# A change to a kernel

A Trainium2 kernel in raw Bass. Each change is traced through the code before it is run; then its result is given, and at the end why.

## The inputs

From the reference program:

~~~python
kernel_name = 'mk_xattn_ffn_d2_seqx_r4_4f4fe9'
~~~

The reference program's inputs, by name, type and shape:

~~~text
x: float32 [16, 256, 256]
ctx_1024: float32 [16, 256, 256]
L0_xattn_Wk: float32 [256, 256]
L0_xattn_Wv: float32 [256, 256]
L0_xattn_bv: float32 [256]
L0_xattn_Wq: float32 [256, 256]
L0_xattn_bq: float32 [256]
L0_xattn_Wo: float32 [256, 256]
L0_xattn_bo: float32 [256]
L0_ffn_ln_g: float32 [256]
L0_ffn_ln_b: float32 [256]
L0_ffn_wq: float32 [256, 256]
L0_ffn_wk: float32 [256, 256]
L0_ffn_wv: float32 [256, 256]
L0_ffn_wo: float32 [256, 256]
L0_ffn_gate_w: float32 [8, 256]
L0_ffn_w1: float32 [8, 256, 1024]
L0_ffn_b1: float32 [8, 1024]
L0_ffn_w2: float32 [8, 1024, 256]
L0_ffn_b2: float32 [8, 256]
L1_xattn_Wq: float32 [256, 256]
L1_xattn_bq: float32 [256]
L1_xattn_Wk: float32 [256, 256]
L1_xattn_bk: float32 [256]
L1_xattn_Wv: float32 [256, 256]
L1_xattn_bv: float32 [256]
L1_ffn_wq: float32 [256, 256]
L1_ffn_bq: float32 [256]
L1_ffn_wk: float32 [256, 256]
L1_ffn_bk: float32 [256]
L1_ffn_wv: float32 [256, 256]
L1_ffn_bv: float32 [256]
L1_ffn_wo: float32 [256, 256]
L1_ffn_bo: float32 [256]
L1_ffn_ln1_g: float32 [256]
L1_ffn_ln1_b: float32 [256]
L1_ffn_ln2_g: float32 [256]
L1_ffn_ln2_b: float32 [256]
L1_ffn_wr: float32 [256, 8]
L1_ffn_w1: float32 [8, 256, 1024]
L1_ffn_b1: float32 [8, 1024]
L1_ffn_w2: float32 [8, 1024, 256]
L1_ffn_b2: float32 [8, 256]
~~~

## The kernel

This version passes the check below. Parts that the changes do not touch are left out, as marked.

~~~python
from contextlib import ExitStack
from itertools import product as product_of
import concourse.bass as bass
from concourse import mybir
F32 = mybir.dt.float32
F32R = mybir.dt.float32r
I32 = mybir.dt.int32
ALU = mybir.AluOpType
ACT = mybir.ActivationFunctionType
AX = mybir.AxisListType.X
P = 128
EPS = 1e-5
SLOT = 32
PARTS = 3
MROW = PARTS * SLOT
C_MASK = {8: 0, 16: 4}
C_SEL, C_HALF, C_EPS, C_FIRST, C_BASE, C_TRI, C_IDENT, C_ALL = 8, 12, 16, 20, 28, 36, 164, 292
def now(eng, value):
    eng.compute_val(value)
    return value
# ... lines 21 to 24 left out
class Events:
    def __init__(self, sem, names):
        self.sem, self.names, self.done = sem, names.split(), []
    def start(self, eng):
        eng.sem_inc(self.sem, 1)
    def before(self, rnd):
        return rnd * len(self.names) + 1
    def at(self, rnd, name):
        return rnd * len(self.names) + self.names.index(name) + 2
    def tick(self, name):
        assert self.names[len(self.done) % len(self.names)] == name, (self.names, self.done, name)
        self.done.append(name)
        return self.sem, 1
class Heads:
    def __init__(self, name, width, D, sem):
        self.width = width
        self.nh = SLOT // width
        self.slots = D // SLOT
        self.pairs = self.nh // 2
        self.units = 2 * self.pairs
        self.heads = D // width
        self.groups = self.heads // 4
        self.scale = float(width) ** -0.5
# ... lines 48 to 52 left out
        self.rows = sem(f"{name}_rows")
        self.st = sem(f"{name}_st")
# ... lines 55 to 97 stand in the diff
    DC, FC = D // P, FD // P
    assert S == 2 * P and DC == 2 and FC == 8 and B % NE == 0
# ... lines 100 to 102 left out
    tok_d = scratch["tokens"].rearrange("(b t p) d -> b p t d", p=P, t=2)
    w1_d = a["L0_ffn_w1"].rearrange("e (c p) f -> e p c f", p=P)
    w2_d = a["L0_ffn_w2"].rearrange("e (f p) d -> e p f d", p=P)
    with ExitStack() as stack:
        def sb(name, shape, dt=F32):
            return stack.enter_context(nc.sbuf_tensor(name, shape, dt))
        def tile(name, dt=F32):
            return sb(name, [P, 2, D], dt)
        MA, WA, MC, WvC = tile("MA"), tile("WA"), tile("MC"), tile("WvC")
# ... lines 112 to 118 stand in the diff
        bqbk = sb("bqbk", [P, 1])
        X0, CX, XB, X1, X1c, Yc, X2, X3, XF, N, Y, YB = (
            tile(n) for n in ("X0", "CX", "XB", "X1", "X1c", "Yc", "X2", "X3", "XF", "N", "Y", "YB"))
# ... lines 122 to 129 stand in the diff
        st = sb("st", [P, 20])
        W1, W2, B2 = sb("W1", [P, DC, FD]), sb("W2", [P, FC, D]), sb("B2", [P, 1, D])
        HT = sb("HT", [P, FC, 2 * P])
        KS = HT[:, :, :].rearrange("p (c g) t -> p c g t", c=DC)
        KSs = HT
        QS = {8: sb("QS0", [P, 8, D], F32R), 16: sb("QS1", [P, 8, D], F32R)}
        KM = {8: sb("KM0", [P, 8, 4, D], F32R), 16: sb("KM1", [P, 8, 2, D], F32R)}
        MX, MH, MT = sb("MX", [P, 2, 2, 4]), sb("MH", [P, 2, 2, 4], F32R), sb("MT", [P, 2, 2, P])
        PT = sb("PT", [P, 8, 2, D])
        VA = {w: sb(f"VA{w}", [P, 2, D // w * (w + 1) + SLOT - w - 1]) for w in (8, 16)}
# ... lines 140 to 152 stand in the diff
        s_load, s_zero, s_cst, s_setpe, s_set = (sem(n) for n in ("s_load", "s_zero", "s_cst", "s_setpe", "s_set"))
        s_x, s_cxA, s_cxC, s_w, s_store = (sem(n) for n in ("s_x", "s_cxA", "s_cxC", "s_w", "s_store"))
        s_stack = {(s, w): sem(f"s_stack_{w}{s}") for s in "BD" for w in "kq"}
        STACKED = 16 * PARTS * 4
        h0, h1 = Heads("h0", 8, D, sem), Heads("h1", 16, D, sem)
        pe = {"A": Events(sem("pe_A"), "nT cxT qT s pT cT o"),
              "B1": Events(sem("pe_B1"), "nT k q v"), "HB": Events(sem("pe_HB"), "os0 os1 os2 os3"),
# ... lines 160 to 166 stand in the diff
               "C": Events(sem("dve_C"), "bn mv uw n cxT c0 c max mxs mxc nb z rs diag pT x"),
               "D1": Events(sem("dve_D1"), "bn mv uw y n kl ql v"), "HD": Events(sem("dve_HD"), "rh0 os0 rh1 os1"),
# ... lines 169 to 175 stand in the diff
        def wait(eng, table, part, rnd, name):
            eng.wait_ge(table[part].sem, table[part].at(rnd, name))
# ... lines 178 to 192 left out
        def _(sp):
# ... lines 194 to 202 left out
            def ready(table, part, rnd, name):
                value = now(sp, table[part].at(rnd, name))
                sp.wait_ge(s_cst, 1)
                sp.wait_ge(table[part].sem, value)
# ... lines 207 to 216 left out
            sp.sem_inc(s_store, 16)
            def stacks(part, s, width, b):
                for w, name, parts, heads_, rests_ in (("k", "kl", (0, 0, 1), KH, KL), ("q", "ql", (0, 1, 0), QH, QL)):
# ... lines 220 to 222 left out
                    for k, rest in enumerate(parts):
                        for g in range(4):
                            src = (rests_ if rest else heads_)[g * SLOT:(g + 1) * SLOT, :, :].bitcast(F32)
# ... lines 226 to 233 stand in the diff
                else:
                    ready(pe, "A", b, "cT")
                    load_cx(1, s_cxA)
                    ready(dve, "A", b, "n")
# ... lines 238 to 259 stand in the diff
                    load_cx(nb, s_cxA)
                    load_x(nb)
# ... lines 262 to 283 stand in the diff
            def ready(sem_, value):
                wait_first(g, (s_cst, 1), sem_, value)
# ... lines 286 to 292 left out
            def power(part, b):
                ready(dve[part].sem, dve[part].at(b, "uw"))
                g.tensor_tensor(rr[:, :], uw[:, :], cst[:, C_HALF:C_HALF + 4], ALU.pow).then_inc(*pool[part].tick("r"))
            g.wait_ge(s_load, NLOAD)
            g.wait_ge(s_set, NSET)
            for events in pool.values():
# ... lines 299 to 316 stand in the diff
                g.tensor_copy(X1c[:, :, :], X1[:, :, :]).then_inc(*pool["HB"].tick("x1"))
# ... lines 318 to 362 stand in the diff
            t.wait_ge(s_load, NLOAD)
            t.wait_ge(s_cst, 2)
            def turn(b, src):
                for c in range(2):
                    for r in range(2):
                        i = t.transpose(halves(b)[:, c, r * P:(r + 1) * P], src[:, r, c * P:(c + 1) * P], ident)
                return i
            def product(b, lhsT, rhs, m=2, last=True):
                for o in range(m):
# ... lines 372 to 378 stand in the diff
            turn(4, raw["WkC"]).then_inc(s_setpe, 1)
            product(5, raw["WqA"], raw["WkA"]).then_inc(s_setpe, 1)
            t.wait_ge(s_set, 4)
            product(6, raw["WvA"], nT).then_inc(s_setpe, 1)
# ... lines 383 to 391 stand in the diff
            i.then_inc(s_setpe, 1)
            for c in range(2):
                i = mm(bank[2][:, 0:D], col("L0_xattn_bv", c).broadcast_to([P, P]), nT[:, c, :], start=c == 0, stop=c == 1)
# ... lines 395 to 398 left out
            t.wait_ge(s_set, NSET)
            for events in pe.values():
                events.start(t)
            def heads(part, before, s, h, b):
# ... lines 403 to 447 left out
                for q in range(h.groups // 2):
                    half, r = divmod(q, 2)
                    if q == 0:
                        t.wait_ge(h.os, base["group"] + h.groups)
                    if q >= 2:
                        wait(t, dve, part, b, f"os{q - 2}")
                    for k in range(4):
                        x = t.transpose(bank[q % 2][:, k * P:(k + 1) * P], OS[:, 4 * half + k, r * P:(r + 1) * P], ident)
                    x.then_inc(*pe[part].tick(f"os{q}"))
                    if q == h.groups // 2 - 1:
# ... lines 458 to 469 stand in the diff
                t.wait_ge(s_cxA, b * 16 + 16)
                turn(7, CX).then_inc(*E.tick("cxT"))
                yield
                wait(t, act, "A", b, "nT")
                product(6, MA, nT).then_inc(*E.tick("qT"))
                yield
                wait(t, act, "A", b, "qT")
                wait(t, dve, "A", b, "cxT")
                product(7, qT, cxT).then_inc(*E.tick("s"))
                yield
                wait(t, act, "A", b, "exp")
                turn(6, PR).then_inc(*E.tick("pT"))
                yield
                wait(t, dve, "A", b, "pT")
                product(7, CX, pT).then_inc(*E.tick("cT"))
                yield
# ... lines 486 to 491 stand in the diff
                yield
                wait(t, act, "B1", b, "zT")
                product(7, wB["wk"], zT).then_inc(*E.tick("k"))
                product(6, wB["wq"], zT).then_inc(*E.tick("q"))
# ... lines 496 to 503 stand in the diff
                if isinstance(b, int) and b == 0:
                    wait(t, dve, "B1", 1, "v")
                else:
                    wait(t, dve, "D2", b - 1, "lg")
                turn(6, AO[8]).then_inc(*E.tick("aoT"))
                yield
                wait(t, dve, "B2", b, "aoT")
                product(7, AOT, wB["wo"]).then_inc(*E.tick("wo"))
                yield
                wait(t, dve, "B2", b, "xf")
                turn(6, XF).then_inc(*E.tick("xfT"))
                yield
                wait(t, dve, "B2", b, "xfT")
                t.wait_ge(s_w, b * 48 + 48)
                for k in range(4):
# ... lines 519 to 530 stand in the diff
                turn(6, N).then_inc(*E.tick("nT"))
                t.wait_ge(s_cxC, b * 16 + 16)
                turn(7, CX).then_inc(*E.tick("cxT"))
                yield
                wait(t, act, "C", b, "nT")
                product(6, MC, nT).then_inc(*E.tick("qT"))
                yield
                wait(t, pool, "C", b, "prT")
                wait(t, dve, "C", b, "cxT")
# ... lines 540 to 548 left out
                wait(t, dve, "C", b, "pT")
                for o in range(2):
                    for c in range(2):
                        mm(halves(6)[:, o, :], CX[:, c, o * P:(o + 1) * P], pT[:, c, :], start=c == 0, stop=False)
                    for r in range(2):
                        x = mm(halves(6)[:, o, r * P:(r + 1) * P], N[:, r, o * P:(o + 1) * P], diag[:, r, :], start=False, stop=r == 1)
                x.then_inc(*E.tick("cT"))
                yield
# ... lines 557 to 562 stand in the diff
                yield
                wait(t, act, "D1", b, "zT")
                product(6, wD["wk"], zT).then_inc(*E.tick("k"))
                product(7, wD["wq"], zT).then_inc(*E.tick("q"))
# ... lines 567 to 574 stand in the diff
                if last:
                    wait(t, dve, "D1", b, "v")
                else:
                    wait(t, dve, "B1", b + 2, "v")
# ... lines 579 to 589 stand in the diff
                    for c in range(2):
# ... lines 591 to 597 stand in the diff
            v.wait_ge(s_cst, 2)
            for w in VA:
                v.memset(VA[w][:, :, 0:D // w * (w + 1)].rearrange("p k (h d) -> p k h d", d=w + 1)[:, :, :, w:w + 1], 1.0)
                nh = SLOT // w
# ... lines 602 to 608 stand in the diff
                v.tensor_copy(dst[:, :, :], halves(b)).then_inc(s_set, 1)
            for n, (dst, b) in enumerate(((MA, 5), (WA, 6), (MC, 7))):
# ... lines 611 to 617 stand in the diff
            v.tensor_tensor(rowA[:, 0, :], bank[2][:, 0:D], rowA[:, 0, :], ALU.add).then_inc(s_set, 1)
            v.wait_ge(s_setpe, 11)
            v.tensor_copy(rowu[:, 0, :], bank[3][:, 0:D]).then_inc(s_set, 1)
            v.wait_ge(s_set, NSET)
# ... lines 622 to 639 left out
            def take(part, bnk, dst, b, name):
                wait(v, pe, part, b, name)
                v.tensor_copy(dst[:, :, :], halves(bnk)).then_inc(*dve[part].tick(name))
# ... lines 643 to 661 left out
            def heads(part, h, b):
                E, Q = dve[part], QS[h.width]
                base = {n: now(v, b * k) for n, k in dict(scored=h.slots * h.units, slot=h.slots).items()}
                for i, p in product_of(range(h.slots + 3), range(h.pairs)):
                    if i < h.slots:
                        for u in range(2 * p, 2 * p + 2):
                            r, pair = divmod(u, h.pairs)
                            n = i * h.units + u
                            v.wait_ge(h.scored, base["scored"] + (n + 1))
                            v.tensor_reduce(MX[:, i % 2, r, 2 * pair:2 * pair + 2], halves(n % 2), AX, ALU.max).then_inc(h.maxed, 1)
                    if 1 <= i <= h.slots and p == 0:
                        v.wait_ge(h.turned, base["slot"] + i)
                        v.tensor_copy(Q[MROW:P, i - 1, :], bank[5][MROW:P, 0:D]).then_inc(h.rows, 1)
                    if i < h.slots and p == h.pairs - 1:
                        v.wait_ge(h.maxed, base["scored"] + (i + 1) * h.units)
                        v.tensor_scalar(MH[:, i % 2, :, 0:h.nh], MX[:, i % 2, :, 0:h.nh], -1.0, None, ALU.mult).then_inc(h.negated, 1)
                        v.wait_ge(h.negated, base["slot"] + (i + 1))
                        if i >= 2:
                            v.wait_ge(h.turned, base["slot"] + (i - 1))
                        v.tensor_copy(MT[:, i % 2, :, MROW:MROW + h.nh], MH[:, i % 2, :, 0:h.nh].bitcast(F32))
                        v.scalar_tensor_tensor(MT[:, i % 2, :, MROW + 4:MROW + 4 + h.nh], MX[:, i % 2, :, 0:h.nh], -1.0,
                                               MH[:, i % 2, :, 0:h.nh].bitcast(F32), ALU.mult, ALU.subtract).then_inc(h.parted, 1)
                    yield
                per = 16 * h.width
                for q in range(h.groups // 2):
                    half, r = divmod(q, 2)
                    ps = bank[q % 2][:, :].rearrange("p (g j d) -> p g j d", g=4, j=4)
                    wait(v, pe, part, b, f"os{q}")
                    v.reciprocal(rh[:, q, :, :], ps[:, :, :, h.width]).then_inc(*E.tick(f"rh{q}"))
                    wait(v, dve, part, b, f"rh{q}")
                    v.tensor_tensor(AO[h.width][:, r, half * per:(half + 1) * per].rearrange("p (g j d) -> p g j d", g=4, j=4), ps[:, :, :, 0:h.width],
                                    rh[:, q, :, :].unsqueeze(3).broadcast_to([P, 4, 4, h.width]), ALU.mult).then_inc(*E.tick(f"os{q}"))
                    yield
            def lin1(b):
                E = dve["A"]
                v.wait_ge(s_x, b * 16 + 16)
                moments("A", X0, b)
# ... lines 699 to 704 stand in the diff
                wait(v, pe, "A", b, "s")
                v.tensor_reduce(st[:, 0:2], halves(7), AX, ALU.max).then_inc(*E.tick("max"))
                wait(v, dve, "A", b, "max")
                v.tensor_scalar(st[:, 2:4], st[:, 0:2], -float(D) ** -0.5, None, ALU.mult).then_inc(*E.tick("nb"))
                yield
                take("A", 6, pT, b, "pT")
# ... lines 711 to 716 stand in the diff
                for r in range(2):
                    x = v.scalar_tensor_tensor(X1[:, r, :], halves(6)[:, r, :], st[:, 6 + r:7 + r], XB[:, r, :], ALU.mult, ALU.add)
# ... lines 719 to 722 left out
                E = dve["B1"]
                wait(v, pool, "B1", b, "r")
# ... lines 725 to 735 stand in the diff
                take("B2", 6, AOT, b, "aoT")
# ... lines 737 to 748 stand in the diff
                wait(v, dve, "B2", b, "x")
                moments("C", X2, b)
                yield
# ... lines 752 to 757 stand in the diff
                for r in range(2):
                    x = v.tensor_tensor_reduce(out=PR[:, r, :], in0=N[:, r, :], in1=rowu[:, 0, :], scale=1.0, scalar=0.0,
                                               op0=ALU.mult, op1=ALU.add, accum_out=st[:, 10 + r:11 + r])
                x.then_inc(*E.tick("c0"))
                wait(v, dve, "C", b, "c0")
                v.tensor_scalar(st[:, 10:12], st[:, 10:12], bqbk[:, 0:1], None, ALU.add).then_inc(*E.tick("c"))
                yield
                wait(v, pe, "C", b, "s")
                v.tensor_reduce(st[:, 0:2], halves(6), AX, ALU.max).then_inc(*E.tick("max"))
# ... lines 767 to 792 left out
                E = dve["D1"]
                wait(v, pool, "D1", b, "r")
# ... lines 795 to 809 stand in the diff
                v.tensor_tensor(XP[:, :, :], halves(7), YB[:, :, :], ALU.add).then_inc(*E.tick("xp"))
                wait(v, dve, "D2", b, "xp")
                moments("D2", XP, b)
                yield
# ... lines 814 to 825 stand in the diff
            for events in act.values():
                events.start(s_)
            def take(part, bnk, dst, b, name, tick=None):
                wait(s_, pe, part, b, name)
                s_.activation(dst[:, :, :], halves(bnk), ACT.Copy).then_inc(*act[part].tick(tick or name))
            def take_cols(part, bnk, dst, b, name, tick, scale=None, bias=None):
                wait(s_, pe, part, b, name)
                for c in range(2):
# ... lines 834 to 845 stand in the diff
                    s_.wait_ge(h.pv, base["group"] + (grp + 1))
                    s_.activation(OS[:, grp, :], bank[4][:, 0:D], ACT.Copy).then_inc(h.os, 1)
                for i, p in product_of(range(h.slots + 3), range(h.pairs)):
                    for j in range(2 * p, 2 * p + 2) if 2 <= i <= h.slots + 1 else ():
                        n = (i - 2) * h.nh + j
                        s_.wait_ge(h.st, base["head"] + (n + 1))
                        if n >= 8:
                            s_.wait_ge(h.pv, base["group"] + (n // 4 - 1))
                        s_.activation(PT[:, n % 8, :, :], halves(2 + n % 2), ACT.Exp, scale=h.scale).then_inc(h.exp, 1)
# ... lines 855 to 864 stand in the diff
                yield
                wait(s_, dve, "A", b, "nb")
                for r in range(2):
                    x = s_.activation(PR[:, r, :], halves(7)[:, r, :], ACT.Exp, bias=st[:, 2 + r:3 + r], scale=float(D) ** -0.5, accum_out=st[:, 4 + r:5 + r])
                x.then_inc(*act["A"].tick("exp"))
                yield
# ... lines 871 to 898 stand in the diff
                yield
                wait(s_, dve, "C", b, "nb")
                for r in range(2):
                    x = s_.activation(PR[:, r, :], halves(6)[:, r, :], ACT.Exp, bias=st[:, 2 + r:3 + r], accum_out=st[:, 4 + r:5 + r])
                x.then_inc(*act["C"].tick("exp"))
                for r in range(2):
                    x = s_.activation(st[:, 8 + r:9 + r], bank[7][:, r:r + 1], ACT.Exp, bias=st[:, 2 + r:3 + r])
                x.then_inc(*act["C"].tick("pn"))
                yield
# ... lines 908 to 926 stand in the diff
    NE, _, FD = a["L1_ffn_w1"].shape
    NT, DC, FC = T // P, D // P, FD // P
# ... lines 929 to 936 left out
    tok_d = scratch["tokens"].rearrange("(n p) d -> n p d", p=P)
# ... lines 938 to 941 left out
    with ExitStack() as stack:
        def sb(name, shape, dt=F32):
            return stack.enter_context(nc.sbuf_tensor(name, shape, dt))
# ... lines 945 to 955 left out
        b1rows, b1T = sb("b1rows2", [NE * FC, P]), sb("b1T2", [P, NE, FC])
# ... lines 957 to 977 left out
        def _(sp):
# ... lines 979 to 989 left out
            with sp.Fori(0, NE // 2) as k:
# ... lines 991 to 993 left out
                nxt = [now(sp, (k * 2 + 2 + i) % NE) for i in range(2)]
# ... lines 995 to 1017 left out
        def _(g):
# ... lines 1019 to 1036 left out
        def _(t):
            mm = t.matmul
# ... lines 1039 to 1078 left out
        def _(s_):
# ... lines 1080 to 1092 left out
        def _(v):
# ... lines 1094 to 1185 left out
def program(nc, a, out):
    B, S, D = a["x"].shape
    T, NE = B * S, a["L1_ffn_w1"].shape[0]
    CAP = -(-T // 4)
    scratch = {n: nc.dram_tensor(f"{n}_dram", (r, D), F32, kind="Internal").ap()
               for n, r in (("residual", T), ("tokens", T), ("slots", NE * CAP), ("outputs", NE * CAP))}
    with ExitStack() as stack:
        def sem(name):
            return stack.enter_context(nc.semaphore(name))
        cst_t = stack.enter_context(nc.sbuf_tensor("cst", [P, C_ALL], F32))
        ones_t = stack.enter_context(nc.sbuf_tensor("ones", [P, P], F32))
        logits = stack.enter_context(nc.sbuf_tensor("logits", [P, T // P, NE], F32))
        bank = [stack.enter_context(nc.psum_tensor(f"bank{i}", [P, 512], F32)) for i in range(8)]
        ident, ones = cst_t[:, C_IDENT:C_IDENT + P], ones_t[:, :]
# ... lines 1200 to 1217 left out
def kernel(**inputs):
# ... lines 1219 to 1225 left out
    B, S, _ = named["x"].shape
# ... lines 1227 to 1234 left out
~~~

## The check

Each version is built for the chip and then run in the instruction-level simulator with its race detector on. The run must end, and the outputs must be finite and agree with the reference within bounds. A version can fail by a data race, a semaphore race, a deadlock, NaN or inf, wrong values, a read of memory that it has not written, or a refusal by the build. The simulator fills memory that was never written with NaN and refuses most reads of bytes that still belong to an earlier tile.

## Change 1, to the kernel above

~~~diff
--- before.py
+++ after.py
@@ -55,43 +55,45 @@
         self.exp = sem(f"{name}_exp")
         self.pv = sem(f"{name}_pv")
         self.os = sem(f"{name}_os")
-def weave(main, side, n_main, n_side):
-    done, early = 0, n_side - MASKS if n_side > MASKS else 0
-    for i in range(n_main):
-        next(main)
-        while done < early and done * (n_main - TAIL[n_main]) < (i + 1) * early:
-            next(side)
-            done += 1
-        if done >= early and i >= n_main - MASKS and done < n_side:
-            next(side)
-            done += 1
-    for _ in range(done, n_side):
-        next(side)
-    assert next(main, None) is None and next(side, None) is None
 def chain(*threads):
     for thread in threads:
         yield from thread
-LIN1, LIN2, POST, HEADS_B, HEADS_D = 12, 19, 5, 26, 13
-MASKS, TAIL = 2, {HEADS_B: 4, HEADS_D: 3}
-def schedule(fori, n, lin1, lin2, post, heads_b, heads_d):
-    def first_half(r, b=True, p=True, l=True, last=False):
-        side = chain(*([post(r - 2, r >= n if isinstance(r, int) else False)] if p else []), *([lin2(r - 1, not last)] if l else []))
-        weave(heads_b(r) if b else iter(()), side, HEADS_B if b else 0, POST * p + LIN2 * l)
-    def second_half(r, d=True, l=True):
-        weave(heads_d(r - 1) if d else iter(()), lin1(r + 1) if l else iter(()), HEADS_D * d, LIN1 * l)
-    second_half(-1, d=False)
-    first_half(0, p=False, l=False)
-    second_half(0, d=False)
-    first_half(1, p=False)
-    second_half(1)
+def steps(thread, n):
+    for _ in range(n):
+        next(thread)
+def weave(main, side, n_main, n_side, tail):
+    done = 0
+    for i in range(n_main):
+        next(main)
+        while done < n_side and done * (n_main - tail) < (i + 1) * n_side:
+            next(side)
+            done += 1
+    steps(side, n_side - done)
+def idle(n):
+    return iter([0] * n)
+LIN1, LIN2, POST, HEADS_B, HEADS_D = 12, 18, 5, 26, 13
+def schedule(fori, n, lin1, lin2, post, heads_b, heads_d, masks_b, masks_d):
+    def round_(r, b=True, p=True, l=True, d=True, ahead=True, last=False):
+        nxt = lin1(r + 1) if ahead else iter(())
+        side = post(r - 2, last) if p else iter(())
+        steps(side, 3 if p else 0)
+        if b:
+            masks_b(r)
+        side = chain(side, lin2(r - 1, ahead) if l else iter(()), (next(nxt) for _ in range(2 * ahead)))
+        weave(heads_b(r) if b else iter(()), side, HEADS_B * b, (POST - 3) * p + LIN2 * l + 2 * ahead, TAIL_B)
+        steps(nxt, 2 * ahead)
+        if d:
+            masks_d(r - 1)
+        weave(heads_d(r - 1) if d else iter(()), nxt, HEADS_D * d, (LIN1 - 4) * ahead, TAIL_D)
+    round_(-1, b=False, p=False, l=False, d=False)
+    round_(0, p=False, l=False, d=False)
+    round_(1, p=False)
     with fori(2, n - 1) as r:
-        first_half(r)
-        second_half(r)
-    first_half(n - 1, last=True)
-    second_half(n - 1, l=False)
-    first_half(n, b=False, last=True)
-    second_half(n, l=False)
-    first_half(n + 1, b=False, l=False)
+        round_(r)
+    round_(n - 1, ahead=False)
+    round_(n, b=False, ahead=False, last=True)
+    round_(n + 1, b=False, l=False, d=False, ahead=False, last=True)
+TAIL_B, TAIL_D = 2, 3
 def layers(nc, a, scratch, sem, ident, ones, cst, logits, bank):
     B, S, D = a["x"].shape
     NE, _, FD = a["L0_ffn_w1"].shape
@@ -112,7 +114,7 @@
         wB = {n: tile(f"wB_{n}") for n in ("wq", "wk", "wv", "wo")}
         wD = {n: tile(f"wD_{n}") for n in ("wq", "wk", "wv", "wo")}
         wr = sb("wr", [P, DC, NE])
-        cols, b1T = sb("cols", [P, 20]), sb("b1T", [P, B, FC])
+        cols, b1T = sb("cols", [P, 24]), sb("b1T", [P, B, FC])
         rowA, rowbvC, rowu, rowbvD, rowboD, rowg2, rowb2 = (
             sb(n, [P, 1, D]) for n in ("rowA", "rowbvC", "rowu", "rowbvD", "rowboD", "rowg2", "rowb2"))
         qkbias = sb("qkbias", [P, 4])
@@ -122,8 +124,8 @@
         nT, cxT, qT, PR, pT, cT, AOT, XFT, H2, RES = (
             tile(n) for n in ("nT", "cxT", "qT", "PR", "pT", "cT", "AOT", "XFT", "H2", "RES"))
         AO = {8: tile("AO0"), 16: tile("AO1")}
-        zT, prT, H2T, XP, YD = pT, AOT, XFT, XF, X2
-        QH, QL, KH, KL = (t[:, :, :].bitcast(F32R) for t in (PR, cT, qT, AOT))
+        zT, prT, AOTD, H2T, XP, YD = pT, AOT, pT, XFT, XF, X2
+        QH, QL, KH, KL = (t[:, :, :].bitcast(F32R) for t in (PR, cT, tile("KH"), AOT))
         diag = sb("diag", [P, 2, P])
         bn, mv = sb("bn", [P, 2, 6]), sb("mv", [P, 2, 2])
         uw, rr = sb("uw", [P, 4]), sb("rr", [P, 4])
@@ -140,13 +142,15 @@
         OS = sb("OS", [P, 8, D])
         rh = sb("rh", [P, 4, 4, 4])
         raw = {n: PT[:, i, :, :] for i, n in enumerate(("WqA", "WkA", "WvA", "WoA", "WqC", "WkC"))}
-        vecs, b1rows = OS[0:20, 0, 0:P], OS[:, 1, 0:P]
+        vecs, b1rows = OS[0:24, 0, 0:P], OS[:, 1, 0:P]
         def halves(b):
             return bank[b][:, :].rearrange("p (c t) -> p c t", c=2)
         def row(t):
             return t[:, :, :].broadcast_to([P, 2, D])
         COLS = ["L0_xattn_bv", "L0_xattn_bq", "L0_ffn_ln_g", "L0_ffn_ln_b", "L1_xattn_bq", "L1_xattn_bk",
-                "L1_ffn_bq", "L1_ffn_bk", "L1_ffn_ln1_g", "L1_ffn_ln1_b"]
+                "L1_ffn_bq", "L1_ffn_bk", "L1_ffn_ln1_g", "L1_ffn_ln1_b",
+                "L1_ffn_ln2_g", "L1_ffn_ln2_b"]
+        NV = 2 * len(COLS)
         def col(name, c):
             i = 2 * COLS.index(name) + c
             return cols[:, i:i + 1]
@@ -160,7 +164,7 @@
               "B2": Events(sem("pe_B2"), "aoT wo xfT f0 f1 f2 f3 y"),
               "C": Events(sem("pe_C"), "nT cxT qT self s pT cT o"),
               "D1": Events(sem("pe_D1"), "nT k q v"), "HD": Events(sem("pe_HD"), "os0 os1"),
-              "D2": Events(sem("pe_D2"), "aoT wo h2T lg")}
+              "D2": Events(sem("pe_D2"), "aoT wo nT lg")}
         dve = {"A": Events(sem("dve_A"), "bn mv uw n cxT max nb pT rs x"),
                "B1": Events(sem("dve_B1"), "bn mv uw y n kl ql v"), "HB": Events(sem("dve_HB"), "rh0 os0 rh1 os1 rh2 os2 rh3 os3"),
                "B2": Events(sem("dve_B2"), "aoT xf xfT x"),
@@ -169,7 +173,7 @@
                "D2": Events(sem("dve_D2"), "aoT xp bn mv uw n h2T lg")}
         pool = {"A": Events(sem("pool_A"), "r xb"), "B1": Events(sem("pool_B1"), "r"), "HB": Events(sem("pool_HB"), "x1 y"),
                 "B2": Events(sem("pool_B2"), "xb"), "C": Events(sem("pool_C"), "r xb prT"), "D1": Events(sem("pool_D1"), "r yb"),
-                "D2": Events(sem("pool_D2"), "r res g h2")}
+                "D2": Events(sem("pool_D2"), "r g h2 res")}
         act = {"A": Events(sem("act_A"), "nT qT exp cT"), "B1": Events(sem("act_B1"), "zT kh qh mask0 mask1"),
                "B2": Events(sem("act_B2"), "f0 f1 f2 f3"), "C": Events(sem("act_C"), "nT qT exp pn cT"),
                "D1": Events(sem("act_D1"), "zT kh qh mask0 mask1")}
@@ -226,8 +230,7 @@
                             sp.dma_start(dst[k * SLOT:(k + 1) * SLOT, :, g, :].bitcast(F32), src).then_inc(s_stack[s, w], 16)
             def lin1(b):
                 first = isinstance(b, int) and b == 0
-                for _ in range(6):
-                    yield
+                yield from idle(6)
                 if not first:
                     ready(pe, "A", b, "cT")
                     load_cx(now(sp, b - 1), s_cxC)
@@ -238,22 +241,19 @@
                     ready(pool, "A", b, "xb")
                     load_x(1)
                 yield
-                yield
+                yield from idle(3)
                 stacks("B1", "B", 8, b)
                 yield
-                for _ in range(3):
-                    yield
+                yield
             def lin2(b, more):
-                for _ in range(8):
-                    yield
+                yield from idle(6)
                 if not (isinstance(b, int) and b == B - 1):
                     nb = now(sp, b + 1)
                     ready(pe, "B2", b, "y")
                     ready(pool, "B2", b, "xb")
                     load_w(nb)
                 yield
-                for _ in range(4):
-                    yield
+                yield from idle(5)
                 ready(pe, "C", b, "cT")
                 if more:
                     nb = now(sp, b + 2)
@@ -262,22 +262,19 @@
                 elif b == B - 2:
                     load_cx(B - 1, s_cxC)
                 yield
-                yield
+                yield from idle(3)
                 stacks("D1", "D", 16, b)
                 yield
-                for _ in range(3):
-                    yield
+                yield
             def post(b, last):
-                yield
-                yield
+                yield from idle(2)
+                ready(pool, "D2", b, "h2")
+                sp.dma_start(tok_d[now(sp, b)], H2[:, :, :]).then_inc(s_store, 16)
                 ready(pool, "D2", b, "res")
                 sp.dma_start(res_d[now(sp, b)], RES[:, :, :]).then_inc(s_store, 16)
-                ready(pool, "D2", b, "h2")
-                sp.dma_start(tok_d[now(sp, b)], H2[:, :, :]).then_inc(s_store, 16)
-                yield
-                yield
-                yield
-            schedule(sp.Fori, B, lin1, lin2, post, lambda b: iter([0] * HEADS_B), lambda b: iter([0] * HEADS_D))
+                yield
+                yield from idle(2)
+            schedule(sp.Fori, B, lin1, lin2, post, lambda b: idle(HEADS_B), lambda b: idle(HEADS_D), lambda b: None, lambda b: None)
             sp.wait_ge(s_store, 16 + B * 32)
         @block.gpsimd
         def _(g):
@@ -299,18 +296,16 @@
                 events.start(g)
             def lin1(b):
                 power("A", b)
+                yield
                 ready(dve["A"].sem, dve["A"].at(b, "n"))
                 g.tensor_tensor(XB[:, :, :], X0[:, :, :], row(rowA), ALU.add).then_inc(*pool["A"].tick("xb"))
                 yield
-                for _ in range(5):
-                    yield
+                yield from idle(5)
                 power("B1", b)
                 yield
-                for _ in range(5):
-                    yield
+                yield from idle(4)
             def heads_b(b):
-                for _ in range(HEADS_B - 1):
-                    yield
+                yield from idle(HEADS_B - 1)
                 if not (isinstance(b, int) and b == 0):
                     ready(dve["B2"].sem, dve["B2"].at(b - 1, "x"))
                 ready(dve["B1"].sem, dve["B1"].at(b, "n"))
@@ -318,45 +313,42 @@
                 g.tensor_copy(Yc[:, :, :], Y[:, :, :]).then_inc(*pool["HB"].tick("y"))
                 yield
             def lin2(b, more):
-                for _ in range(3):
-                    yield
+                yield from idle(3)
                 ready(s_w, b * 48 + 48)
                 ready(pool["HB"].sem, pool["HB"].at(b, "x1"))
                 ready(pool["D2"].sem, pool["D2"].before(b))
                 g.tensor_tensor(XB[:, :, :], X1c[:, :, :], row(B2), ALU.add).then_inc(*pool["B2"].tick("xb"))
-                for _ in range(4):
-                    yield
+                yield
+                yield from idle(2)
                 power("C", b)
                 yield
                 ready(dve["C"].sem, dve["C"].at(b, "n"))
                 g.tensor_tensor(XB[:, :, :], X2[:, :, :], row(rowbvC), ALU.add).then_inc(*pool["C"].tick("xb"))
                 yield
+                yield
                 ready(act["C"].sem, act["C"].at(b, "qT"))
                 g.tensor_tensor(prT[:, :, :], qT[:, :, :], nT[:, :, :], ALU.mult).then_inc(*pool["C"].tick("prT"))
                 yield
-                for _ in range(3):
-                    yield
+                yield from idle(3)
                 power("D1", b)
                 yield
                 ready(dve["D1"].sem, dve["D1"].at(b, "y"))
                 g.tensor_tensor(YB[:, :, :], YD[:, :, :], row(rowboD), ALU.add).then_inc(*pool["D1"].tick("yb"))
                 yield
-                for _ in range(4):
-                    yield
+                yield from idle(3)
             def post(b, last):
                 yield
                 power("D2", b)
                 yield
                 ready(s_store, 16 + b * 32)
-                g.tensor_tensor(RES[:, :, :], X3[:, :, :], XP[:, :, :], ALU.add).then_inc(*pool["D2"].tick("res"))
                 ready(dve["D2"].sem, dve["D2"].at(b, "n"))
                 g.tensor_tensor(XB[:, :, :], N[:, :, :], row(rowg2), ALU.mult).then_inc(*pool["D2"].tick("g"))
                 ready(pool["D2"].sem, pool["D2"].at(b, "g"))
                 g.tensor_tensor(H2[:, :, :], XB[:, :, :], row(rowb2), ALU.add).then_inc(*pool["D2"].tick("h2"))
-                yield
-                yield
-                yield
-            schedule(g.Fori, B, lin1, lin2, post, heads_b, lambda b: iter([0] * HEADS_D))
+                g.tensor_tensor(RES[:, :, :], X3[:, :, :], XP[:, :, :], ALU.add).then_inc(*pool["D2"].tick("res"))
+                yield
+                yield from idle(2)
+            schedule(g.Fori, B, lin1, lin2, post, heads_b, lambda b: idle(HEADS_D), lambda b: None, lambda b: None)
         @block.tensor
         def _(t):
             mm = t.matmul
@@ -372,7 +364,7 @@
                     for c in range(2):
                         i = mm(halves(b)[:, o, :], lhsT[:, c, o * P:(o + 1) * P], rhs[:, c, :], start=c == 0, stop=last and c == 1)
                 return i
-            t.transpose(bank[0][:, 0:20], vecs, ident[0:20, 0:20])
+            t.transpose(bank[0][:, 0:NV], vecs, ident[0:NV, 0:NV])
             t.transpose(bank[1][:, 0:P], b1rows, ident).then_inc(s_setpe, 1)
             turn(2, raw["WoA"]).then_inc(s_setpe, 1)
             turn(3, raw["WqC"]).then_inc(s_setpe, 1)
@@ -383,9 +375,9 @@
             product(7, qT, cxT).then_inc(s_setpe, 1)
             for o in range(2):
                 for c in range(2):
-                    mm(bank[0][:, 4 + o:5 + o], raw["WkA"][:, c, o * P:(o + 1) * P], col("L0_xattn_bq", c), start=c == 0, stop=c == 1)
+                    mm(bank[0][:, NV + o:NV + 1 + o], raw["WkA"][:, c, o * P:(o + 1) * P], col("L0_xattn_bq", c), start=c == 0, stop=c == 1)
                 for c in range(2):
-                    i = mm(bank[0][:, 6 + o:7 + o], cxT[:, c, o * P:(o + 1) * P], col("L1_xattn_bq", c), start=c == 0, stop=c == 1)
+                    i = mm(bank[0][:, NV + 2 + o:NV + 3 + o], cxT[:, c, o * P:(o + 1) * P], col("L1_xattn_bq", c), start=c == 0, stop=c == 1)
             i.then_inc(s_setpe, 1)
             for c in range(2):
                 i = mm(bank[1][:, 0:1], col("L1_xattn_bq", c).broadcast_to([P, P]), col("L1_xattn_bk", c), start=c == 0, stop=c == 1)
@@ -458,12 +450,12 @@
                         wait(t, dve, part, b, f"os{q}")
                     yield
             def lin1(b):
+                yield from idle(2)
                 if isinstance(b, int) and b < 2:
                     if b:
                         wait(t, dve, "B1", 0, "v")
                 else:
                     wait(t, dve, "D1", b - 2, "v")
-                yield
                 E = pe["A"]
                 wait(t, dve, "A", b, "n")
                 turn(6, N).then_inc(*E.tick("nT"))
@@ -486,6 +478,7 @@
                 wait(t, act, "A", b, "cT")
                 product(6, cT, WA).then_inc(*E.tick("o"))
                 yield
+                yield
                 E = pe["B1"]
                 wait(t, dve, "B1", b, "n")
                 turn(7, N).then_inc(*E.tick("nT"))
@@ -496,8 +489,6 @@
                 yield
                 wait(t, dve, "B1", b, "ql")
                 product(6, zT, wB["wv"]).then_inc(*E.tick("v"))
-                yield
-                yield
                 yield
             def lin2(b, more):
                 E = pe["B2"]
@@ -519,12 +510,16 @@
                     if k >= 2:
                         wait(t, act, "B2", b, f"f{k - 2}")
                     product(7 - k % 2, W1[:, :, 2 * k * P:], XFT).then_inc(*E.tick(f"f{k}"))
-                    yield
+                    if k % 2:
+                        yield
                 wait(t, act, "B2", b, "f3")
                 for r in range(2):
                     for f in range(FC):
                         x = mm(halves(7)[:, r, :], HT[:, f, r * P:(r + 1) * P], W2[:, f, :], start=f == 0, stop=f == FC - 1)
+                    if r == 0:
+                        yield
                 x.then_inc(*E.tick("y"))
+                yield
                 yield
                 E = pe["C"]
                 wait(t, dve, "C", b, "n")
@@ -557,6 +552,7 @@
                 wait(t, act, "C", b, "cT")
                 product(7, cT, WvC).then_inc(*E.tick("o"))
                 yield
+                yield
                 E = pe["D1"]
                 wait(t, dve, "D1", b, "n")
                 turn(6, N).then_inc(*E.tick("nT"))
@@ -567,8 +563,6 @@
                 yield
                 wait(t, dve, "D1", b, "ql")
                 product(7, zT, wD["wv"]).then_inc(*E.tick("v"))
-                yield
-                yield
                 yield
             def post(b, last):
                 E = pe["D2"]
@@ -579,11 +573,11 @@
                 turn(6, AO[16]).then_inc(*E.tick("aoT"))
                 yield
                 wait(t, dve, "D2", b, "aoT")
-                product(7, AOT, wD["wo"]).then_inc(*E.tick("wo"))
-                yield
-                yield
-                wait(t, pool, "D2", b, "h2")
-                turn(6, H2).then_inc(*E.tick("h2T"))
+                product(7, AOTD, wD["wo"]).then_inc(*E.tick("wo"))
+                yield
+                yield
+                wait(t, dve, "D2", b, "n")
+                turn(6, N).then_inc(*E.tick("nT"))
                 yield
                 wait(t, dve, "D2", b, "h2T")
                 for r in range(2):
@@ -591,7 +585,7 @@
                         x = mm(bank[7][:, r * NE:(r + 1) * NE], H2T[:, c, r * P:(r + 1) * P], wr[:, c, :], start=c == 0, stop=c == 1)
                 x.then_inc(*E.tick("lg"))
                 yield
-            schedule(t.Fori, B, lin1, lin2, post, lambda b: heads("HB", "B1", "B", h0, b), lambda b: heads("HD", "D1", "D", h1, b))
+            schedule(t.Fori, B, lin1, lin2, post, lambda b: heads("HB", "B1", "B", h0, b), lambda b: heads("HD", "D1", "D", h1, b), lambda b: None, lambda b: None)
         @block.vector
         def _(v):
             v.wait_ge(s_load, NLOAD)
@@ -602,7 +596,7 @@
                 for slot in range(8):
                     v.tensor_copy(KM[w][MROW:P, slot, :, :], cst[MROW:P, C_SEL:C_SEL + nh].unsqueeze(2).broadcast_to([SLOT, nh, D]))
             v.wait_ge(s_setpe, 1)
-            v.tensor_copy(cols[:, 0:20], bank[0][:, 0:20])
+            v.tensor_copy(cols[:, :], bank[0][:, 0:NV])
             v.tensor_copy(b1T[:, :, :].rearrange("p b f -> p (b f)"), bank[1][:, 0:P]).then_inc(s_set, 1)
             for n, (dst, b) in enumerate(((nT, 2), (qT, 3), (cxT, 4))):
                 v.wait_ge(s_setpe, 2 + n)
@@ -611,7 +605,7 @@
                 v.wait_ge(s_setpe, 5 + n)
                 v.tensor_copy(dst[:, :, :], halves(b)).then_inc(s_set, 1)
             v.wait_ge(s_setpe, 8)
-            v.tensor_copy(qkbias[:, :], bank[0][:, 4:8]).then_inc(s_set, 1)
+            v.tensor_copy(qkbias[:, :], bank[0][:, NV:NV + 4]).then_inc(s_set, 1)
             v.wait_ge(s_setpe, 9)
             v.tensor_copy(bqbk[:, :], bank[1][:, 0:1]).then_inc(s_set, 1)
             v.wait_ge(s_setpe, 10)
@@ -699,6 +693,7 @@
                 yield
                 wait(v, pool, "A", b, "r")
                 norm(N, X0, 0).then_inc(*E.tick("n"))
+                yield
                 take("A", 7, cxT, b, "cxT")
                 yield
                 yield
@@ -711,6 +706,7 @@
                 v.reciprocal(st[:, 6:8], st[:, 4:6]).then_inc(*E.tick("rs"))
                 yield
                 yield
+                v.wait_ge(pool["HB"].sem, pool["HB"].before(b))
                 wait(v, pe, "A", b, "o")
                 wait(v, pool, "A", b, "xb")
                 wait(v, dve, "A", b, "rs")
@@ -725,11 +721,10 @@
                 norm(Y, X1, 0).then_inc(*E.tick("y"))
                 norm(N, X1, 2).then_inc(*E.tick("n"))
                 yield
+                yield
                 rests("B1", b, 6, 7, False)
                 yield
                 values("B1", b, 8, 6, False)
-                yield
-                yield
                 yield
             def lin2(b, more):
                 E = dve["B2"]
@@ -737,12 +732,12 @@
                 yield
                 wait(v, pe, "B2", b, "wo")
                 wait(v, pool, "HB", b, "y")
+                v.wait_ge(pool["D2"].sem, pool["D2"].before(b))
                 v.tensor_tensor(XF[:, :, :], halves(7), Yc[:, :, :], ALU.add).then_inc(*E.tick("xf"))
                 yield
                 take("B2", 6, XFT, b, "xfT")
                 yield
-                for _ in range(4):
-                    yield
+                yield from idle(3)
                 wait(v, pe, "B2", b, "y")
                 wait(v, pool, "B2", b, "xb")
                 v.tensor_tensor(X2[:, :, :], halves(7), XB[:, :, :], ALU.add).then_inc(*E.tick("x"))
@@ -752,6 +747,7 @@
                 E = dve["C"]
                 wait(v, pool, "C", b, "r")
                 norm(N, X2, 0).then_inc(*E.tick("n"))
+                yield
                 take("C", 7, cxT, b, "cxT")
                 yield
                 wait(v, dve, "C", b, "n")
@@ -795,15 +791,14 @@
                 norm(YD, X3, 0).then_inc(*E.tick("y"))
                 norm(N, X3, 2).then_inc(*E.tick("n"))
                 yield
+                yield
                 rests("D1", b, 7, 6, True)
                 yield
                 values("D1", b, 16, 7, True)
-                yield
-                yield
                 yield
             def post(b, last):
                 E = dve["D2"]
-                take("D2", 6, AOT, b, "aoT")
+                take("D2", 6, AOTD, b, "aoT")
                 yield
                 wait(v, pe, "D2", b, "wo")
                 wait(v, pool, "D1", b, "yb")
@@ -814,12 +809,15 @@
                 wait(v, pool, "D2", b, "r")
                 norm(N, XP, 0).then_inc(*E.tick("n"))
                 yield
-                take("D2", 6, H2T, b, "h2T")
+                wait(v, pe, "D2", b, "nT")
+                for c in range(2):
+                    x = v.tensor_scalar(H2T[:, c, :], halves(6)[:, c, :], col("L1_ffn_ln2_g", c), col("L1_ffn_ln2_b", c), ALU.mult, ALU.add)
+                x.then_inc(*E.tick("h2T"))
                 yield
                 wait(v, pe, "D2", b, "lg")
                 v.tensor_copy(logits[:, bass.ts(b, 2), :], bank[7][:, 0:2 * NE].rearrange("p (t e) -> p t e", t=2)).then_inc(*E.tick("lg"))
                 yield
-            schedule(v.Fori, B, lin1, lin2, post, lambda b: heads("HB", h0, b), lambda b: heads("HD", h1, b))
+            schedule(v.Fori, B, lin1, lin2, post, lambda b: heads("HB", h0, b), lambda b: heads("HD", h1, b), lambda b: None, lambda b: None)
         @block.scalar
         def _(s_):
             s_.wait_ge(s_set, NSET)
@@ -834,12 +832,13 @@
                     kw = {} if scale is None else {"scale": col(scale, c)}
                     x = s_.activation(dst[:, c, :], halves(bnk)[:, c, :], ACT.Identity, bias=bias(c), **kw)
                 x.then_inc(*act[part].tick(tick))
-            def masks(part, s, w, b, half):
+            def masks(part, s, w, b):
                 s_.wait_ge(s_stack[s, "k"], b * STACKED + STACKED)
-                for j in range(SLOT // w):
-                    x = s_.activation(KM[w][0:MROW, 4 * half:4 * half + 4, j, :], KSs[0:MROW, 4 * half:4 * half + 4, :], ACT.Copy,
-                                      scale=cst[0:MROW, C_MASK[w] + j:C_MASK[w] + j + 1])
-                x.then_inc(*act[part].tick(f"mask{half}"))
+                for half in range(2):
+                    for j in range(SLOT // w):
+                        x = s_.activation(KM[w][0:MROW, 4 * half:4 * half + 4, j, :], KSs[0:MROW, 4 * half:4 * half + 4, :], ACT.Copy,
+                                          scale=cst[0:MROW, C_MASK[w] + j:C_MASK[w] + j + 1])
+                    x.then_inc(*act[part].tick(f"mask{half}"))
             def heads(n_steps, h, b):
                 base = {n: now(s_, b * k) for n, k in dict(head=h.heads, group=h.groups).items()}
                 def outputs(grp):
@@ -855,10 +854,9 @@
                     if i >= 3 and p == h.pairs - 1 and (i - 2) * h.nh % 4 == 0:
                         outputs((i - 2) * h.nh // 4 - 1)
                     yield
-                for _ in range(n_steps - (h.slots + 3) * h.pairs):
-                    yield
+                yield from idle(n_steps - (h.slots + 3) * h.pairs)
             def lin1(b):
-                yield
+                yield from idle(2)
                 take("A", 6, nT, b, "nT")
                 yield
                 take_cols("A", 6, qT, b, "qT", "qT", bias=lambda c: qkbias[:, c:c + 1])
@@ -871,28 +869,24 @@
                 yield
                 take("A", 7, cT, b, "cT")
                 yield
-                yield
+                yield from idle(2)
                 take_cols("B1", 7, zT, b, "nT", "zT", "L0_ffn_ln_g", lambda c: col("L0_ffn_ln_b", c))
                 yield
                 take("B1", 7, KH, b, "k", "kh")
                 take("B1", 6, QH, b, "q", "qh")
                 yield
                 yield
-                masks("B1", "B", 8, b, 0)
-                yield
-                masks("B1", "B", 8, b, 1)
-                yield
             def lin2(b, more):
-                for _ in range(3):
-                    yield
+                yield from idle(3)
                 for k in range(4):
                     for f in (2 * k, 2 * k + 1):
                         if f % 2 == 0:
                             wait_first(s_, (s_set, NSET), pe["B2"].sem, pe["B2"].at(b, f"f{k}"))
                         x = s_.activation(HT[:, f, :], halves(7 - k % 2)[:, f % 2, :], ACT.Gelu, bias=b1T[:, bass.ts(b, 1), f])
                     x.then_inc(*act["B2"].tick(f"f{k}"))
-                    yield
-                yield
+                    if k % 2:
+                        yield
+                yield from idle(3)
                 take("C", 6, nT, b, "nT")
                 yield
                 take_cols("C", 6, qT, b, "qT", "qT", bias=lambda c: qkbias[:, 2 + c:3 + c])
@@ -908,19 +902,15 @@
                 yield
                 take("C", 6, cT, b, "cT")
                 yield
-                yield
+                yield from idle(2)
                 take_cols("D1", 6, zT, b, "nT", "zT", "L1_ffn_ln1_g", lambda c: col("L1_ffn_ln1_b", c))
                 yield
                 take_cols("D1", 6, KH, b, "k", "kh", bias=lambda c: col("L1_ffn_bk", c))
                 take_cols("D1", 7, QH, b, "q", "qh", bias=lambda c: col("L1_ffn_bq", c))
                 yield
                 yield
-                masks("D1", "D", 16, b, 0)
-                yield
-                masks("D1", "D", 16, b, 1)
-                yield
-            schedule(s_.Fori, B, lin1, lin2, lambda b, last: iter([0] * POST),
-                     lambda b: heads(HEADS_B, h0, b), lambda b: heads(HEADS_D, h1, b))
+            schedule(s_.Fori, B, lin1, lin2, lambda b, last: idle(POST), lambda b: heads(HEADS_B, h0, b), lambda b: heads(HEADS_D, h1, b),
+                     lambda b: masks("B1", "B", 8, b), lambda b: masks("D1", "D", 16, b))
 def experts(nc, a, out, scratch, sem, ident, ones, cst, logits, bank):
     B, S, D = a["x"].shape
     T = B * S
~~~

### Trace

1. Hunks, in order.
 - Scheduler: `weave` loses its asserts. `round_` runs three post steps, `masks_b`, heads_b woven with the rest of post, lin2 and two lin1 steps, then two more lin1 steps, `masks_d`, and heads_d woven with eight lin1 steps. LIN2 goes from 19 to 18.
 - Buffers: `cols` grows to 24, `KH` leaves `qT` for its own tile, and `AOTD = pT`. `vecs` takes 24 rows, and `COLS` gains `L1_ffn_ln2_g` and `L1_ffn_ln2_b`.
 - Events: PE D2 is `aoT wo nT lg`; Pool D2 is `r g h2 res`.
 - SP and Pool: idle counts move, and the two stores and `res` are reordered.
 - PE: setup uses NV, lin1 and lin2 shift, `y` is split by a yield, and D2 transposes N.
 - DVE: new waits on pool HB and D2, and `h2T` as two tensor_scalars.
 - ACT: masks are separate calls; idles shift.

2. Do step counts still agree, now that the asserts are gone?
 - lin1 PE: 0-1 idle, 2 nT/cxT, 3 qT, 4 s, 5 pT, 6 cT, 7 o, 8 idle, 9 nT, 10 k/q, 11 v: 12.
 - lin1 DVE: 0 moments, 1 n, 2 cxT, 3 idle, 4 max, 5 pT/rs, 6 idle, 7 x, 8 y/n, 9 idle, 10 rests, 11 values: 12.
 - lin1 ACT: 2 nT, 3 qT, 4 exp, 6 cT, 9 zT, 10 kh/qh, 11 idle: 12. Pool: 1+1+5+1+4. SP: 6+1+3+1+1.
 - lin2 PE: aoT 0, wo 1, xfT 2, f0/f1 3, f2/f3 4, y 5-6, idle 7, nT 8, qT 9, s 10, cT 12, o 13, idle 14, nT 15, k/q 16, v 17. Part of the middle is left out, but the old total of 19 fixes it.
 - ACT lin2: 3+2+3, nT 8, qT 9, exp 10, cT 12, zT 15, kh 16, 17. Pool: xb 3, r 6, xb 7, prT 9, r 13, yb 14, then three. SP: 6+1+5+1+3+1+1. All 18.
 - Post is five on each engine. Heads: 11*2+4=26 and 11+2=13.

 The counts match, so no thread stops short.

3. Can the interleaving deadlock? Each lin1 and lin2 wait names the same or an earlier step. Examples: PE 8 needs DVE n at 7, which needs Pool r at 6, which needs DVE uw at 6, which needs PE y at 6, which needs ACT f3 at 4. PE f2 and f3 at 4 need only ACT f0 and f1 at 3. Post: DVE n 2 needs Pool r 1; PE nT 3 needs n 2. The first PE waits: lin1(r+1) waits D1 r-1 v, and lin2(r-1) precedes it. lin2(r-1) waits D2 r-2 lg, which post(r-2) precedes. post(r-2) waits B1 r v, from the round before. At r=n, `last` selects D1 n-2 v, produced in round n-1. None looks ahead.

4. Event order: ACT B1 ticks zT kh qh in round r-1 and mask0 mask1 at the head of round r, before the next zT. Round -1 starts the cycle, and the loop body begins at mask0 and ends at qh. D1 runs wholly inside one round. Pool post issues power (r), g, h2, res, matching the new list. The tick assertion holds.

5. Space. D=256 gives 2048 bytes per tile; B*FC=128 gives B=16. Taking NE=8:
 - constants, ones, logits 2704; MA to WvC 8192; wB/wD 16384; wr, cols, b1T 672; rows 7168; small biases 20;
 - 12 tiles 24576; 10 tiles 20480; AO 4096; KH 2048; diag 1024; stats 176;
 - W1/W2/B2 17408; HT 8192; QS 16384; KM 49152; MX/MH/MT 2176; PT 16384; VA 4784; OS 8192; rh 256.

 The sum is 210468 bytes. The Trainium skill's SBUF page gives about 208 KiB usable, 212992 bytes. About 2.5 KB remains; NE=16 would add 1088 bytes and still fit.

6. Setup. `transpose(bank[0][:, 0:NV], vecs, ident[0:NV, 0:NV])` has 24 input partitions and a [128,24] output. The bias matmuls go to columns 24 to 27, and DVE reads `NV:NV + 4` in the same order. PE waits `s_set` 4 before them, after the cols copy. Each two-matmul group closes before the next starts in bank 0, so `first_mm` clearing breaks no open sum. The loads of the four new vecs rows and NLOAD are in left-out lines; nothing printed fixes a count of twenty there.

7. Is `h2T` the same value? Bank 6 holds N transposed with channel c*128+p on partition p. `col("L1_ffn_ln2_g", c)` is column 20+c and the bias 22+c, one value per partition. N*g+b equals H2 transposed. Both pointer scalars are fp32, the input is PSUM and the output SBUF: legal. DVE waits pe nT; PE waits h2T for `lg`. N is next overwritten at C n, which waits Pool C r, queued behind the B2 xb that waits `pool["D2"].before(b)`, so g has finished reading too.

8. Does AOTD collide with zT? post(r-2) writes pT after lin1(r), whose `v` product read zT; DVE waited on that v in values. The next pT write, C pT, follows DVE's wait on D2 wo. Why not AOT there: B stacks(r) may still read KL=AOT. Using pT avoids that.

9. Stack sources. B stacks(r) read PR, cT, KH and AOT. The first such overwrite is DVE's B2 aoT into AOT, waiting on PE's transpose. In `weave`, PE runs heads_b step 0 first, and its scores need masks (ACT waits the full k count) and the q stack; the heads wait lines are left out. D stacks(r-1): lin1(r+1) steps 0 to 3 write N, XB, cxT, nT, qT, none a source now that KH left qT. PR is written at step 4, after PE's heads_d step 0. KH's next write by ACT follows masks_d, which waits s_stack k in the same queue.

10. HT as KS: masks_b reads it before ACT's f0 writes it. D stacks wait on kl, after y. masks_d reads it before ACT's kh, which kl of B needs before B stacks rewrite it. Ordered.

11. Early lin1 steps. Could X1 be overwritten before Pool copies it? `v.wait_ge(pool["HB"].sem, pool["HB"].before(b))` with b=r+1 covers HB(r). Pool does lin1 0-1 by i=23 and copies at i=25, needing nothing later from DVE. Could XF overwrite XP while `res` reads it? `pool["D2"].before(b)` now ends with res of b-1, closing it and X3 too. For b=0 both values are 1, supplied by `start`. XB A waits dve A n, after C x read XB.

12. PSUM. Splitting `y` leaves r=0 complete before heads matmuls in other banks; r=1 starts a new group in bank 7 and leaves r=0's data. PE's lin1 bank 6/7 use waits D1 v. post's bank 7 for `lg` follows DVE's xp read, implied by n. No conflict appears.

13. Stores: SP waits h2, then res, each by its own value; Pool waits `16 + b * 32`, the full count of all earlier stores, before rewriting H2 or RES.

14. Weighing: no fault is found. The riskiest access is the early AOT/PR reuse against stack DMAs, closed by main-first `next(main)` in `weave` with PE's heads waiting on stacks and masks. Residual doubt is the unseen load of four new rows and the heads waits. The forecast is that the version passes.

Verdict before the run: it passes the check (chance of passing: 80 in 100).

### Result

The version passed the check.

## Why change 1 passed

A near version failed with a data race:

~~~text
RaceCondition: Single-core race (core 0)
WRITE(X1) without proper synchronization with prior op READ(X1) which is Pool instruction #20, but this WRITE is only synchronized with Pool instructions through #19.
Prior Instruction I-501 :  PL TensorCopy wait:S[dve_B1]>=6 out=[dt.float32@X1c_set:[[512, 128], [1, 512]]] in=[dt.float32@X1_set:[[512, 128], [1, 512]]]  update:S[pool_HB]++1
[cut]
~~~

From that version to this one:

~~~diff
--- before.py
+++ after.py
@@ -69,6 +69,5 @@
             next(side)
             done += 1
-    for _ in range(done, n_side):
-        next(side)
+    steps(side, n_side - done)
 def idle(n):
     return iter([0] * n)
@@ -126,6 +125,6 @@
             tile(n) for n in ("nT", "cxT", "qT", "PR", "pT", "cT", "AOT", "XFT", "H2", "RES"))
         AO = {8: tile("AO0"), 16: tile("AO1")}
-        zT, prT, H2T, XP, YD = pT, AOT, XFT, XF, X2
-        QH, QL, KH, KL = (t[:, :, :].bitcast(F32R) for t in (PR, cT, qT, AOT))
+        zT, prT, AOTD, H2T, XP, YD = pT, AOT, pT, XFT, XF, X2
+        QH, QL, KH, KL = (t[:, :, :].bitcast(F32R) for t in (PR, cT, tile("KH"), AOT))
         diag = sb("diag", [P, 2, P])
         bn, mv = sb("bn", [P, 2, 6]), sb("mv", [P, 2, 2])
@@ -575,5 +574,5 @@
                 yield
                 wait(t, dve, "D2", b, "aoT")
-                product(7, AOT, wD["wo"]).then_inc(*E.tick("wo"))
+                product(7, AOTD, wD["wo"]).then_inc(*E.tick("wo"))
                 yield
                 yield
@@ -708,4 +707,5 @@
                 yield
                 yield
+                v.wait_ge(pool["HB"].sem, pool["HB"].before(b))
                 wait(v, pe, "A", b, "o")
                 wait(v, pool, "A", b, "xb")
@@ -733,4 +733,5 @@
                 wait(v, pe, "B2", b, "wo")
                 wait(v, pool, "HB", b, "y")
+                v.wait_ge(pool["D2"].sem, pool["D2"].before(b))
                 v.tensor_tensor(XF[:, :, :], halves(7), Yc[:, :, :], ALU.add).then_inc(*E.tick("xf"))
                 yield
@@ -798,5 +799,5 @@
             def post(b, last):
                 E = dve["D2"]
-                take("D2", 6, AOT, b, "aoT")
+                take("D2", 6, AOTD, b, "aoT")
                 yield
                 wait(v, pe, "D2", b, "wo")
@@ -854,6 +855,5 @@
                         outputs((i - 2) * h.nh // 4 - 1)
                     yield
-                for _ in range(n_steps - (h.slots + 3) * h.pairs):
-                    yield
+                yield from idle(n_steps - (h.slots + 3) * h.pairs)
             def lin1(b):
                 yield from idle(2)
~~~

The exposed spot is DVE's write of `X1` in `lin1(b)`, while Pool may still be copying the previous batch's `X1` into `X1c`.

In the kernel before the change, `lin1(r+1)` ran wholly after `heads_b(r)`. Pool issued the copy first and `xb` of A afterwards, so DVE's existing `wait(v, pool, "A", b, "xb")` also covered the copy.

The change weaves the first two `lin1` steps into `heads_b`. Pool therefore ticks `xb` before the copy, which still stands at the last of the 26 steps.

`v.wait_ge(pool["HB"].sem, pool["HB"].before(b))` restores the order. The value is 2b+1, which is exactly `y` of batch b-1, and `x1` comes before `y`.

The near version lacks this line. Its message names Pool's copy from X1 to X1c, #20, with the write ordered only through #19. `S[dve_B1]>=6` is `n` of batch 0. That #19 is the `xb` of batch 1 is likely, since the message does not name it.

The deciding rule comes from the message: a wait orders a write only behind the Pool instructions that it covers. Of the other differing hunks, two only rewrite idle or stepping loops to the same effect. The rest, `AOTD`, the own tile for `KH` and the D2 wait before `XF`, concern reuses that this run does not show; no version with only those missing is shown.

On a chip. No chip run of this version is shown, and a pass in the simulator leaves that open.

The trace in hindsight. The forecast was right. Step 11 decided it: it asked whether X1 could be overwritten before Pool copies it, placed Pool's two early `lin1` steps ahead of the copy at i=25, and closed the question with the HB wait. Recounted, `before(r+1)` is 2r+3, which equals `y` of r, and the woven steps end by i=22, inside its "by i=23". The D2 value 4b+1 is `res` of b-1. The byte sum 210468 and the step counts 12, 18, 5, 26 and 13 also hold. Step 6 on the vecs load, step 9 on the heads waits and part of step 2 rested on left-out lines; the pass settles those for the check. Step 14 ranked the stack sources as riskier than X1.

To carry over. When a schedule change moves a producer's tick ahead of another read on the same queue, check every wait on that tick that also covered the read, and look for a new wait on the read's own event.
